# A change to a kernel

A Trainium2 kernel in raw Bass. Each change is traced through the code before it is run; then its result is given, and at the end why.

## The inputs

The reference program's inputs, by name, type and shape:

~~~text
L0_attn_x: float32 [2, 512, 256]
L0_attn_Wq: float32 [3, 256, 256]
L0_attn_Wk: float32 [3, 256, 256]
L0_attn_Wv: float32 [3, 256, 256]
L0_attn_fc_w: float32 [256, 256]
L0_attn_fc_b: float32 [256]
L0_ffn_W_up: float32 [1024, 256]
L0_ffn_W_gate: float32 [1024, 256]
L0_ffn_W_down: float32 [256, 1024]
L1_attn_W_Q: float32 [16, 256, 128]
L1_attn_W_K: float32 [16, 256, 128]
L1_attn_W_V: float32 [16, 256, 128]
L1_attn_W_O: float32 [16, 128, 256]
L1_attn_b_Q: float32 [16, 128]
L1_attn_b_K: float32 [16, 128]
L1_attn_b_V: float32 [16, 128]
L1_attn_b_O: float32 [256]
L1_ffn_weight: float32 [256, 256]
L1_ffn_bias: float32 [256]
~~~

## The kernel

This version passes the check below. Parts that the changes do not touch are left out, as marked.

~~~python
from contextlib import ExitStack
import concourse.bass as bass
from concourse import mybir
F32 = mybir.dt.float32
F32R = mybir.dt.float32r
BF16 = mybir.dt.bfloat16
ALU = mybir.AluOpType
ACT = mybir.ActivationFunctionType
AX = mybir.AxisListType
RADD = bass.bass_isa.ReduceOp.add
P = 128
D = 256
KD = D // P
HALVES = 2
SEQ = 512
CT = SEQ // P
TILES = HALVES * CT
EPS = 1e-5
H0 = 3
WARM = 8
DE = 1024
ECH = DE // P
FFN_STEPS = HALVES * ECH
QUAD = P // CT
V_GROUPS = 3
MOVED = 10
STORES = 16 * 2
LOADS = 16 * CT
H1 = 16
DH = 128
PAIRS = H1 // 2
WINDOWS = 2 * H1
QSCALE = float(1.0 / (DH ** 0.5))
MASKED = 1e30
HIGHEST = 3.0e38
W_COLS = KD * 2 * DH
PACK = 4 * W_COLS
BIASES = 6
QMAX = 127.0
QMIN = -128.0
ROUND = 1.5 * 2.0 ** 23
def build(nc, x, wq0, wk0, wv0, fcT, fcb, wupT, wgateT, wdownT, pack1, bias_all, bo1, qw, qb, out):
    ctx = ExitStack()
    with ctx:
        def sb(name, shape, dt=F32, where=ctx):
            return where.enter_context(nc.sbuf_tensor(name, shape, dt))
        def sem(name):
            return ctx.enter_context(nc.semaphore(name))
        X = sb("X", [P, TILES, D])
        XN = sb("XN", [P, CT, D])
# ... lines 51 to 111 left out
        BT = [sb(f"BT{i}", [P, MOVED, P], F32, memb) for i in range(2)]
        MV = [sb(f"MV{i}", [P, MOVED, P], F32, memb) for i in range(2)]
# ... lines 114 to 117 left out
        XQT = sb("XQT", [P, TILES, KD, P], BF16)
        OUT = sb("OUT", [P, TILES, D])
# ... lines 120 to 125 left out
        SM = sb("SM", [P, 2, SEQ])
        PR = sb("PR", [P, CT, SEQ])
# ... lines 128 to 130 left out
        SIL = sb("SIL", [P, 3, SEQ], F32, memf)
        HID = sb("HID", [P, 3, SEQ], F32, memf)
# ... lines 133 to 136 left out
        Z_lo = [sb(f"Z_lo{i}", [P, 2, SEQ], F32R) for i in range(2)]
        nmax1 = sb("nmax1", [P, CT])
        sum1 = sb("sum1", [P, CT])
        rec1 = sb("rec1", [P, CT])
        xam = sb("xam", [P, TILES])
        xs = sb("xs", [P, TILES])
        xinv = sb("xinv", [P, TILES])
        W_hi = [W_hi0, sb("W_hi1", [P, 3, KD, 2 * DH], F32R)]
        W_lo = [W_lo0, sb("W_lo1", [P, 3, KD, 2 * DH], F32R)]
        WO_hi = [WO_hi0, sb("WO_hi1", [P, 2, D], F32R)]
        WO_lo = [WO_lo0, sb("WO_lo1", [P, 2, D], F32R)]
        turned_dram = nc.dram_tensor("turned_dram", (2, P, MOVED, P), F32, kind="Internal").ap()
        bank = [ctx.enter_context(nc.psum_tensor(f"bank{i}", [P, 512], F32)) for i in range(8)]
        ld_x = [sem(f"ld_x{b}") for b in range(HALVES)]
        ld_qk0 = [sem(f"ld_qk0_{h}") for h in range(H0)]
        ld_v0 = [sem(f"ld_v0_{h}") for h in range(H0)]
        ld_fc, ld_bias, ld_qw = sem("ld_fc"), sem("ld_bias"), sem("ld_qw")
        warm_set = sem("warm_set")
        ld_w = [sem(f"ld_w{i}") for i in range(3)]
        ld_pack = [sem(f"ld_pack{i}") for i in range(4)]
        st_out = sem("st_out")
        table_set = sem("table_set")
        pool_step, consts, masks = sem("pool_step"), sem("consts"), sem("masks")
        ln_stats, ln_aggr, ln_var = sem("ln_stats"), sem("ln_aggr"), sem("ln_var")
        ln_rstd, ln_norm = sem("ln_rstd"), sem("ln_norm")
        xt_psum, xt_hi, xt_lo = sem("xt_psum"), sem("xt_hi"), sem("xt_lo")
        x_biased, x_added = sem("x_biased"), sem("x_added")
        qw_step, qw_diag = sem("qw_step"), sem("qw_diag")
        qw_psum, qw_done = sem("qw_psum"), sem("qw_done")
        pj0_psum, pj0_hi, pj0_done = sem("pj0_psum"), sem("pj0_hi"), sem("pj0_done")
        s0_psum, s0_max, s0_exp = sem("s0_psum"), sem("s0_max"), sem("s0_exp")
        e0_hi, e0_lo, r0 = sem("e0_hi"), sem("e0_lo"), sem("r0")
        o0_psum = sem("o0_psum")
        t_abs, t_sum, t_step, t_neg, t_ready = (sem(n) for n in ("t_abs", "t_sum", "t_step", "t_neg", "t_ready"))
        up_psum, gate_psum, silu_done, prod_done = (sem(n) for n in ("up_psum", "gate_psum", "silu_done", "prod_done"))
        hid_hi, hid_lo, down_done = sem("hid_hi"), sem("hid_lo"), sem("down_done")
        wa_hi, wa_dve, wa_pool = sem("wa_hi"), sem("wa_dve"), sem("wa_pool")
        wb_dve, wb_pool, bias_ready = sem("wb_dve"), sem("wb_pool"), sem("bias_ready")
        ld_bias1 = sem("ld_bias1")
        pj_psum, pj_hi, pj_lo = sem("pj_psum"), sem("pj_hi"), sem("pj_lo")
        s_psum, s_max, s_exp, s_rec, p_norm = (sem(n) for n in ("s_psum", "s_max", "s_exp", "s_rec", "p_norm"))
        t_psum, pt_hi, t_free = sem("t_psum"), sem("pt_hi"), sem("t_free")
        bt_done = sem("bt_done")
        stored = [sem(f"stored{i}") for i in range(2)]
        moved = [sem(f"moved{i}") for i in range(2)]
        mv_hi, mv_lo = sem("mv_hi"), sem("mv_lo")
        z_psum, z_hi, z_free = sem("z_psum"), sem("z_hi"), sem("z_free")
        o_psum, o_free = sem("o_psum"), sem("o_free")
        q_absmax, q_scale, q_inv, q_clip, q_round = (
            sem(n) for n in ("q_absmax", "q_scale", "q_inv", "q_clip", "q_round"))
        q_ready, qt_psum, qt_done, y_psum = (sem(n) for n in ("q_ready", "qt_psum", "qt_done", "y_psum"))
        y_scaled, y_weighted = sem("y_scaled"), sem("y_weighted")
        y_product = sem("y_product")
        y_done = sem("y_done")
        block = ctx.enter_context(nc.Block())
        def steps(text):
            return [(step[0], int(step[1])) for step in text.split()]
        FIRST_MOVED, LAST_MOVED = 0, WINDOWS - 7
        STEADY_PE = (steps("S0 Q0 S1 O0 S2 K1 S3 V2 B0"),
                     steps("S0 Q0 S1 O0 S2 K1 S3 V2 B0"))
        STEADY_ACT = (steps("C3 S0 C2 Q0 S1 C1 C0 S2 K1 S3 V2 B0"),
                      steps("C3 S0 C2 Q0 S1 C1 C0 S2 K1 S3 V2 B0"))
        STEADY_DVE = (steps("S0 U3 S1 Q0 S2 O0 G0 G1 G2 G3 R0 S3 K1 U0 U1 R1 U2 V2 B0"),
                      steps("S0 U3 S1 Q0 S2 O0 G0 G1 G2 G3 R0 S3 K1 U0 U1 R1 U2 V2 B0"))
        EVEN_PE = steps("T0 T1 S0 O0 T2 T3 S1 Q0 S2 O1 K1 A0 S3 V2")
        EVEN_ACT = steps("T0 T1 W2 S0 T2 T3 S1 Q0 S2 K1 A0 S3")
        EVEN_DVE = steps("T0 T1 S0 W2 O0 T2 T3 S1 Q0 S2 O1 R0 K1 S3 A0 R1")
        ODD_PE = steps("T0 T1 S0 Q0 T2 T3 S1 S2 K1 A0 S3 V2")
        ODD_ACT = steps("T0 T1 W2 S0 Q0 T2 T3 S1 S2 K1 A0 S3")
        PE_ORDER = {w: STEADY_PE[w % 2] for w in range(1, LAST_MOVED + 1)} | {
            0: steps("S0 S1 Q0 S2 K1 S3 V2"),
            WINDOWS - 6: steps("T0 T1 S0 O0 S1 T2 T3 Q0 S2 K1 B0 S3 V2 A0"),
            WINDOWS - 5: EVEN_PE,
            WINDOWS - 4: EVEN_PE,
            WINDOWS - 3: ODD_PE,
            WINDOWS - 2: steps("T0 T1 S0 S1 O0 S2 T2 T3 S3 O1"),
            WINDOWS - 1: steps("T0 T1 B0 T2 A0 T3 O0 A1 O1 I0 I1")}
        ACT_ORDER = {w: STEADY_ACT[w % 2] for w in range(1, LAST_MOVED + 1)} | {
            0: steps("W2 S0 S1 Q0 S2 K1 S3 V2"),
            WINDOWS - 6: steps("T0 T1 S0 C3 C2 C1 C0 S1 T2 Q0 S2 T3 K1 B0 S3 A0"),
            WINDOWS - 5: EVEN_ACT,
            WINDOWS - 4: EVEN_ACT,
            WINDOWS - 3: ODD_ACT,
            WINDOWS - 2: steps("T0 T1 S0 S1 T2 S2 T3 W2 S3"),
            WINDOWS - 1: steps("T0 T1 B0 T2 A0 T3 A1 X0 I0 I1")}
        DVE_ORDER = {w: STEADY_DVE[w % 2] for w in range(1, LAST_MOVED)} | {
            0: steps("U3 S0 W2 S1 Q0 S2 R0 S3 K1 U0 U1 R1 U2 V2"),
            LAST_MOVED: steps("S0 U3 S1 Q0 S2 O0 G0 G1 G2 G3 R0 S3 K1 R1 V2 B0"),
            WINDOWS - 6: steps("S0 T0 T1 O0 S1 G3 T2 Q0 S2 T3 R0 K1 B0 S3 R1 A0"),
            WINDOWS - 5: EVEN_DVE,
            WINDOWS - 4: steps("T0 T1 S0 W2 O0 T2 T3 S1 L0 Q0 S2 O1 L1 R0 K1 S3 A0 R1 L2"),
            WINDOWS - 3: steps("T0 T1 S0 W2 N0 Q0 T2 T3 S1 N1 S2 R0 K1 N2 S3 A0 R1 N3"),
            WINDOWS - 2: steps("T0 T1 S0 S1 X0 S2 T2 R0 T3 W2 S3 O0 R1 X1 X2 O1"),
            WINDOWS - 1: steps("T0 T1 B0 T2 A0 T3 X3 O0")}
        ORDERS = {"pe": PE_ORDER, "act": ACT_ORDER, "dve": DVE_ORDER}
        HALF_OF = [b for _ in range(PAIRS - 2) for b in range(HALVES)] + [0, 0, 1, 1]
        PAIR_OF = [p for p in range(PAIRS - 2) for _ in range(HALVES)] + [PAIRS - 2, PAIRS - 1] * 2
        FIRST_GROUP = [PAIR_OF.index(p) for p in range(PAIRS)]
        def place(w):
            return PAIR_OF[w // 2], HALF_OF[w // 2], w % 2
        def loads_v(w):
            return w % 2 == 0 and w // 2 + 1 in FIRST_GROUP[1:]
        def loads_k(w):
            return w % 2 == 1 and (w + 3) // 2 in FIRST_GROUP[1:]
        def loads_o(w):
            if w == WINDOWS - 6:
                return PAIRS - 1
            return PAIR_OF[(w + 1) // 2] if w % 2 == 1 and (w + 1) // 2 in FIRST_GROUP[1:PAIRS - 1] else 0
        def s_bank(w, c):
            return bank[2 + c] if by_dma(w) and by_dma(w - 1) else bank[2 + c % 2]
        def by_dma(w):
            return FIRST_MOVED <= w <= LAST_MOVED
        def moved_blocks(c):
            return slice((0, 1, 3, 6)[c], (1, 3, 6, MOVED)[c])
        def moved_windows(w):
            return max(0, min(w, LAST_MOVED + 1) - FIRST_MOVED)
        def turns(w):
            return CT * (w - moved_windows(w))
        def out_part(w, c):
            if w > LAST_MOVED + 2:
                return w // 2 - (w < WINDOWS - 1), c
            if w == LAST_MOVED + 2:
                return w // 2 - 1, c
            return (w - 3) // 2 if w % 2 else (w - 4) // 2, 1 - w % 2
        def window_work(engine, w):
            for kind, c in ORDERS[engine][w]:
                if w <= 2 and kind == "O":
                    continue
                yield kind, c
        LN_BANKS = {0: (0, 1), 1: (0, 1), 2: (0, 1), 3: (0, 1), 4: (0, 1), 5: (6, 7)}
        GF_USES = 2 * H0
        def y_use(s, j):
            return GF_USES + (j if s == 0 else 2 + 6 * (s - 1) + CT + j)
        def v_use(s, m):
            return GF_USES + 2 + 6 * s + m
        def pj0_bank(use):
            return bank[3 + use % 3]
        QUANTISED = ((0, CT), (CT, CT + 2), (CT + 2, TILES))
        Y_BANKS = (1, 0, 1, 0, 2, 1, 3, 0)
        def q_bank(t, n=1):
            k = (0, 1, 6, 4)[t // 2]
            return bank[k][:].bitcast(BF16)[:, t % 2 * D:(t % 2 + n) * D]
        GROUPS = ((0, CT), (CT, CT + 2), (CT + 2, TILES))
        def out_bank(g, r):
            last_groups = {WINDOWS // 2 - 2: 0, WINDOWS // 2 - 1: 5}
            return bank[last_groups.get(g, 7) if r == 1 else 7]
        def split_mm(pe, dst, a_hi, a_lo, b_hi, b_lo, first, last, share=False):
            pe.matmul(dst, a_hi, b_hi, start=first, stop=False, skip_group_check=share)
            pe.matmul(dst, a_hi, b_lo, start=False, stop=False, skip_group_check=share)
            return pe.matmul(dst, a_lo, b_hi, start=False, stop=last, skip_group_check=share)
        def half_cols(b, c=0, n=CT):
            return slice(b * SEQ + c * P, b * SEQ + (c + n) * P)
        @block.sync
        def _(sp):
            for h in range(H0):
                sp.dma_start(Wk_sb[:, KD * h:KD * (h + 1), :],
                             wk0[h].rearrange("(k p) e -> p k e", p=P)).then_inc(ld_qk0[h], 16)
            sp.dma_start(X[:, 0:CT, :], x[0].rearrange("(c p) d -> p c d", p=P)).then_inc(ld_x[0], 16)
            for h in range(H0):
                sp.dma_start(Wv_sb[:, KD * h:KD * (h + 1), :],
                             wv0[h].rearrange("(k p) e -> p k e", p=P)).then_inc(ld_v0[h], 16)
            sp.dma_start(X[:, CT:TILES, :], x[1].rearrange("(c p) d -> p c d", p=P)).then_inc(ld_x[1], 16)
            for dst, row in ((fcb_bc, fcb), (bo_bc, bo1), (qb_bc, qb)):
                sp.dma_start(dst[:], row.rearrange("(a d) -> a d", a=1).to_broadcast([P, D])).then_inc(ld_bias, 16)
            sp.dma_start(qw_sb[:], qw.rearrange("(k p) d -> p k d", p=P)).then_inc(ld_qw, 16)
            for i, w in enumerate((wupT, wgateT)):
                sp.dma_start(wraw[:, i, :].rearrange("p (k e) -> p k e", k=KD),
                             w.rearrange("(k p) e -> p k e", p=P)).then_inc(ld_w[i], 16)
            sp.dma_start(wraw[:, 2, :].rearrange("p (k d) -> p k d", k=ECH),
                         wdownT.rearrange("(k p) d -> p k d", p=P)).then_inc(ld_w[2], 16)
            def load_part(p, part):
                cols = slice(part * W_COLS, (part + 1) * W_COLS)
                sp.dma_start(stage[:, cols], pack1[p][:, cols]).then_inc(ld_pack[part], 16)
            for part in range(4):
                load_part(0, part)
            sp.dma_start(bias1[:].rearrange("p a b -> p (a b)"), bias_all[:, :]).then_inc(ld_bias1, 16)
            sp.wait_ge(wa_dve, 1)
            load_part(1, 0)
            sp.wait_ge(wa_pool, 2)
            load_part(1, 1)
            load_part(1, 2)
            sp.wait_ge(wb_pool, 1)
            load_part(1, 3)
            for w in range(FIRST_MOVED, LAST_MOVED + 1):
                if w >= FIRST_MOVED + 2:
                    sp.wait_ge(moved[w % 2], LOADS * ((w - FIRST_MOVED) // 2))
                for blocks, turned in ((slice(0, 6), 3), (slice(6, MOVED), 4)):
# ... lines 324 to 329 left out
                for j in range(CT):
                    sp.dma_start(MV[w % 2][j * QUAD:(j + 1) * QUAD, :, :].rearrange("r b (i c) -> r b i c", i=CT),
                                 turned_dram[w % 2].rearrange("(i r) b (j c) -> j r b i c", i=CT, j=CT)[j]
                                 ).then_inc(moved[w % 2], 16)
                q = PAIR_OF[(w + 3) // 2] if loads_k(w) else PAIRS
                if q < PAIRS - 1:
                    sp.wait_ge(wa_dve, q + 1)
                    load_part(q + 1, 0)
                q = PAIR_OF[w // 2 + 1] if loads_v(w) else PAIRS
                if q < PAIRS - 1:
                    sp.wait_ge(wa_pool, 2 * q + 2)
# ... lines 341 to 354 left out
        def _(pe):
            def layernorm_turn(k):
                b = k % 2
                b0, b1 = LN_BANKS[k]
                for c in range(CT):
                    pe.wait_ge(ln_norm, CT * k + c + 1)
                    for j, bk in enumerate((b0, b1)):
                        mm = pe.transpose(bank[bk][:, c * P:(c + 1) * P], XN[:, c, j * P:(j + 1) * P], ident[:])
                mm.then_inc(xt_psum, 1)
# ... lines 364 to 366 left out
            for g in range(GF_USES):
                h = g % H0
                if g < H0:
                    pe.wait_ge(ld_qk0[h], 32)
                else:
                    pe.wait_ge(ld_v0[h], 16)
                    pe.wait_ge(ld_fc, 16)
# ... lines 374 to 379 left out
                for e in range(KD):
                    for d in range(KD):
                        if g < H0:
                            lhs, rhs = Wq_sb[:, KD * h + d, e * P:(e + 1) * P], Wk_sb[:, KD * h + d, :]
                        else:
                            lhs, rhs = Wv_sb[:, KD * h + d, e * P:(e + 1) * P], fcT_sb[:, d, :]
                        mm = pe.matmul(dst[:, e * D:(e + 1) * D], lhs, rhs, start=(d == 0), stop=(d == KD - 1))
                mm.then_inc(pj0_psum, 1)
            def int8_weights():
                pe.wait_ge(qw_diag, 1)
                for j in range(KD):
                    mm = pe.matmul(bank[6][:, j * P:(j + 1) * P], ones[:], diag[:, j, :], start=True, stop=True)
                mm.then_inc(qw_psum, 1)
                pe.wait_ge(qw_diag, 2)
                turned = bank[7][:].bitcast(BF16)
                for o in range(KD):
                    for d in range(KD):
                        mm = pe.transpose(turned[:, d * D + o * P:d * D + (o + 1) * P],
                                          wq_b[:, o, d * P:(d + 1) * P], ident_b[:])
                mm.then_inc(qw_psum, 1)
            def project_y(s):
                b, h = divmod(s, H0)
                pe.wait_ge(xt_lo, 2 * (b + 1))
                for j in range(KD):
                    use = y_use(s, j)
                    pe.wait_ge(pj0_done, use - 2)
                    for k in range(KD):
                        mm = split_mm(pe, pj0_bank(use)[:], GF_hi[:, h, k, j * P:(j + 1) * P],
                                      GF_lo[:, h, k, j * P:(j + 1) * P], XT_hi[:, k, half_cols(b)],
                                      XT_lo[:, k, half_cols(b)], k == 0, k == KD - 1)
                    mm.then_inc(pj0_psum, 1)
            def scores0(s, m):
                b, h = divmod(s, H0)
                i = CT * s + m
                if i >= 3:
                    pe.wait_ge(s0_exp, i - 2)
                if i == 2 * CT:
                    pe.wait_ge(xt_lo, 4)
                for k in range(KD):
                    mm = split_mm(pe, bank[i % 3][:], XT_hi[:, k, half_cols(b, m, 1)], XT_lo[:, k, half_cols(b, m, 1)],
                                  Y_hi[:, k, :], Y_lo[:, k, :], k == 0, k == KD - 1)
                mm.then_inc(s0_psum, 1)
            def values0(s, m):
                b, h = divmod(s, H0)
                use = v_use(s, m)
                pe.wait_ge(pj0_done, use - 2)
                for k in range(KD):
                    mm = split_mm(pe, pj0_bank(use)[:, 0:D], XT_hi[:, k, half_cols(b, m, 1)],
                                  XT_lo[:, k, half_cols(b, m, 1)], GF_hi[:, H0 + h, k, :], GF_lo[:, H0 + h, k, :],
                                  k == 0, k == KD - 1)
                mm.then_inc(pj0_psum, 1)
# ... lines 431 to 446 left out
            for s in range(steps0):
# ... lines 448 to 460 left out
                if s + 1 < steps0:
                    project_y(s + 1)
                    if s == 1:
                        pe.wait_ge(s0_exp, 2 * CT)
                        layernorm_turn(1)
                else:
                    pe.wait_ge(s0_exp, CT * steps0)
                    layernorm_turn(2)
# ... lines 469 to 483 left out
            def down(q):
                b, e = divmod(q, ECH)
                pe.wait_ge(hid_lo, q + 1)
                if e == 0:
                    pe.wait_ge(x_added, CT * (HALVES + b))
                for c in range(CT):
                    dst = bank[6 + c // 2][:, (c % 2) * D:(c % 2 + 1) * D]
                    pe.matmul(dst, HID_hi[:, q % 3, c * P:(c + 1) * P], T_down[:, e, :],
                              start=(e == 0 and c % 2 == 0), stop=False, skip_group_check=True)
                    mm = pe.matmul(dst, HID_lo[:, q % 3, c * P:(c + 1) * P], T_down[:, e, :],
                                   start=False, stop=(e == ECH - 1), skip_group_check=True)
                mm.then_inc(down_done, 1)
# ... lines 496 to 504 left out
            def project_qk(w, which):
                p, b, h = place(w)
                if 3 * w + which >= 2:
                    pe.wait_ge(pj_lo, 3 * w + which - 1)
                for k in range(KD):
                    cols = slice(h * DH, (h + 1) * DH)
                    mm = split_mm(pe, bank[(3 * w + which) % 2][:], W_hi[p % 2][:, which, k, cols],
                                  W_lo[p % 2][:, which, k, cols], XT_hi[:, k, half_cols(b)],
                                  XT_lo[:, k, half_cols(b)], k == 0, k == KD - 1)
                mm.then_inc(pj_psum, 1)
            def project_v(w):
                p, b, part = place(w)
                pe.wait_ge(pj_lo, 3 * w + 1)
                for i in range(2):
                    c = 2 * part + i
                    for k in range(KD):
                        mm = split_mm(pe, bank[(3 * w + 2) % 2][:, i * 2 * DH:(i + 1) * 2 * DH],
                                      XT_hi[:, k, half_cols(b, c, 1)], XT_lo[:, k, half_cols(b, c, 1)],
                                      W_hi[p % 2][:, 2, k, :], W_lo[p % 2][:, 2, k, :], k == 0, k == KD - 1)
                mm.then_inc(pj_psum, 1)
            def scores(w, c):
# ... lines 526 to 528 left out
                if by_dma(w) and by_dma(w - 1):
                    pe.wait_ge(s_max, 4 * w + c - (3 if w > FIRST_MOVED + 1 else 1 if c < 2 else 2))
                elif not (w == 0 and c < 2):
                    pe.wait_ge(s_max, 4 * w + c - 1)
# ... lines 533 to 539 left out
            def turn(w, c):
                pe.wait_ge(p_norm, 4 * w + c + 1)
                if turns(w) > 0 or c > 1:
                    pe.wait_ge(t_free, turns(w) + c - 1)
                for j in range(c + 1):
                    mm = pe.transpose(bank[4 + c % 2][:, j * P:(j + 1) * P], PR[:, c, j * P:(j + 1) * P], ident[:])
                mm.then_inc(t_psum, 1)
            def attend(w):
                g, h = divmod(w, 2)
                if by_dma(w):
                    pe.wait_ge(mv_lo, CT * moved_windows(w + 1))
                else:
                    pe.wait_ge(t_free, turns(w + 1))
                pe.wait_ge(z_free, w + 1)
# ... lines 554 to 562 left out
            def attend_half(r):
                w = WINDOWS - 1
                g, h = divmod(w, 2)
                pe.wait_ge(t_free, turns(w) + 2 + 2 * r)
                for j in range(2 * r + 2):
                    cols = slice(max(2 * r, j) * P, 2 * (r + 1) * P)
                    v = (slice(None), CT * (g % V_GROUPS) + j, slice(h * DH, (h + 1) * DH))
                    mm = split_mm(pe, bank[2 + r][:, cols], V_hi[v], V_lo[v], PT_hi[w % 2][:, j, cols],
                                  PT_lo[w % 2][:, j, cols],
                                  j == 0, j == 2 * r + 1, share=True)
                mm.then_inc(z_psum, 1)
# ... lines 574 to 588 left out
            def int8_turn(t0, t1):
                for t in range(t0, t1):
                    pe.wait_ge(q_ready, t + 1)
                    for k in range(KD):
                        mm = pe.transpose(q_bank(t)[:, k * P:(k + 1) * P], XQ_b[:, t, k * P:(k + 1) * P], ident_b[:])
                    mm.then_inc(qt_psum, 1)
            def int8_product(t0, t1):
                for t in range(t0, t1):
                    pe.wait_ge(qt_done, CT if t < CT else t + 1)
                    if t >= 2:
                        pe.wait_ge(y_scaled, min(t - 1, CT))
                    for k in range(KD):
                        mm = pe.matmul(bank[Y_BANKS[t]][:, 0:D], XQT[:, t, k, :], wqT[:, k, :],
                                       start=(k == 0), stop=(k == KD - 1))
                    mm.then_inc(y_psum, 1)
            def window(w):
                p = PAIR_OF[w // 2]
                for kind, c in window_work("pe", w):
# ... lines 607 to 621 left out
                    elif kind in "QK":
                        q = PAIR_OF[w // 2 + 1]
                        if kind == "K":
                            pe.wait_ge(wa_pool, 2 * q + 1)
                        else:
                            pe.wait_ge(wa_dve, q + 1)
                        if kind == "Q" and w == 0:
# ... lines 629 to 657 left out
        def _(act):
# ... lines 659 to 662 left out
            def layernorm_hi(k):
                b = k % 2
                act.wait_ge(xt_psum, k + 1)
                for j, bk in enumerate(LN_BANKS[k]):
                    act.copy(XT_hi[:, j, half_cols(b)], bank[bk][:]).then_inc(xt_hi, 1)
            for g in range(GF_USES):
                act.wait_ge(pj0_psum, g + 1)
                act.mul(GF_hi[:, g, :, :].rearrange("p k e -> p (k e)"), pj0_bank(g)[:],
                        1.0 / D ** 0.5 if g < H0 else 1.0 / H0).then_inc(pj0_hi, 1)
                if g == H0 + 1:
                    layernorm_hi(0)
            def y_hi(s):
                for j in range(KD):
                    use = y_use(s, j)
                    act.wait_ge(pj0_psum, use + 1)
                    act.copy(Y_hi[:, j, :], pj0_bank(use)[:]).then_inc(pj0_hi, 1)
            y_hi(0)
            for s in range(HALVES * H0):
                def exp0(m):
                    i = CT * s + m
                    act.wait_ge(s0_max, i + 1)
                    if s > 0:
                        act.wait_ge(e0_lo, CT * (s - 1) + m + 1)
                    act.activation(E0[:, m, :], bank[i % 3][:], ACT.Exp, bias=nmax0[:, m:m + 1], scale=1.0,
                                   accum_out=sum0[:, m:m + 1]).then_inc(s0_exp, 1)
                def e_hi(m):
                    act.wait_ge(s0_exp, CT * s + m + 1)
                    act.copy(E0_hi[:, m, :], E0[:, m, :]).then_inc(e0_hi, 1)
                def v_hi(m):
                    use = v_use(s, m)
                    act.wait_ge(pj0_psum, use + 1)
                    act.wait_ge(r0, CT * s + m + 1)
                    act.activation(V0_hi[:, m, :], pj0_bank(use)[:, 0:D], ACT.Copy,
                                   scale=rec0[:, m:m + 1]).then_inc(pj0_hi, 1)
# ... lines 697 to 718 left out
            def silu(q):
                act.wait_ge(up_psum, q + 1)
                if q >= 3:
                    act.wait_ge(prod_done, q - 2)
                act.activation(SIL[:, q % 3, :], bank[2 + q % 2][:], ACT.Silu, scale=tscale[:, 0:1]).then_inc(silu_done, 1)
            def hidden_hi(q):
                act.wait_ge(prod_done, q + 1)
                if q >= 3:
                    act.wait_ge(down_done, q - 2)
                act.copy(HID_hi[:, q % 3, :], HID[:, q % 3, :]).then_inc(hid_hi, 1)
# ... lines 729 to 743 left out
            def project_hi(w, which):
                p, b, h = place(w)
                act.wait_ge(pj_psum, 3 * w + which + 1)
                src = bank[(3 * w + which) % 2][:]
                if which == 2:
                    t0 = CT * (w // 2 % V_GROUPS) + 2 * h
                    ins = act.copy(V_hi[:, t0:t0 + 2, :].rearrange("p t e -> p (t e)"), src)
                else:
                    dst = (Q_hi, K_hi)[which][:, w % 2, :]
                    ins = act.activation(dst, src, ACT.Identity, bias=bias1[:, p, 2 * which + h:2 * which + h + 1],
                                         scale=1.0)
                ins.then_inc(pj_hi, 1)
            def exp1(w, c):
                act.wait_ge(s_max, 4 * w + c + 1)
                act.activation(PR[:, c, 0:(c + 1) * P], SM[:, c % 2, 0:(c + 1) * P], ACT.Exp,
                               bias=nmax1[:, c:c + 1], scale=-1.0, accum_out=sum1[:, c:c + 1]).then_inc(s_exp, 1)
            def probs_hi(w, c):
                act.wait_ge(t_psum, turns(w) + c + 1)
                act.copy(PT_hi[w % 2][:, 0:c + 1, c * P:(c + 1) * P],
                         bank[4 + c % 2][:, 0:(c + 1) * P].rearrange("p (j q) -> p j q", q=P)).then_inc(pt_hi, 1)
            def moved_hi(w, c):
                if c == CT - 1:
                    act.wait_ge(moved[w % 2], LOADS * ((w - FIRST_MOVED) // 2 + 1))
                act.copy(PT_hi[w % 2][:, 0:c + 1, c * P:(c + 1) * P], MV[w % 2][:, moved_blocks(c), :]).then_inc(mv_hi, 1)
            def z_high(w):
                p, b, h = place(w)
                g = w // 2
                act.wait_ge(z_psum, w + 1)
                act.activation(Z_hi[g % 2][:, h, :], bank[6][:], ACT.Identity, bias=bias1[:, p, 4 + h:5 + h],
                               scale=1.0).then_inc(z_hi, 1)
            def z_high_half(r):
                p, b, h = place(WINDOWS - 1)
                g = WINDOWS // 2 - 1
                cols = slice(2 * r * P, 2 * (r + 1) * P)
                act.wait_ge(z_psum, WINDOWS + r)
                act.activation(Z_hi[g % 2][:, h, cols], bank[2 + r][:, cols], ACT.Identity, bias=bias1[:, p, 4 + h:5 + h],
                               scale=1.0).then_inc(z_hi, 1)
            def quantised(g):
                t0, t1 = QUANTISED[g]
                act.wait_ge(q_round, g + 1)
                for t in range(t0, t1, 2):
                    act.activation(XQ_b[:, t:t + 2, :], XQ2[:, t % CT:t % CT + 2, :], ACT.Copy, bias=-ROUND,
                                   scale=1.0).then_inc(q_ready, 2)
            def int8_turned(g):
                for t in range(*QUANTISED[g], 2):
                    act.wait_ge(qt_psum, t + 2)
                    act.copy(XQT[:, t:t + 2, :, :].rearrange("p t k n -> p (t k n)"), q_bank(t, 2)).then_inc(qt_done, 2)
# ... lines 791 to 799 left out
            def scale_tokens():
                act.wait_ge(q_scale, 1)
                for t in range(CT):
                    act.wait_ge(y_psum, t + 1)
                    act.activation(OUT[:, t, :], bank[Y_BANKS[t]][:, 0:D], ACT.Copy,
                                   scale=xs[:, t:t + 1]).then_inc(y_scaled, 1)
# ... lines 806 to 838 left out
        def _(pool):
# ... lines 840 to 850 left out
            def rstd(k, c0=0, c1=CT):
                pool.wait_ge(ln_var, k + 1 + (c0 > 0))
                pool.tensor_tensor(ln_rs[:, c0:c1], ln_ve[:, c0:c1], neg_half[:, c0:c1], ALU.pow).then_inc(ln_rstd, 1)
            def add_bias(k, bias, c0=0, c1=CT):
                b = k % 2
                pool.wait_ge(ln_norm, CT * k + c1)
                for c in range(c0, c1):
                    t = CT * b + c
                    pool.tensor_tensor(X[:, t, :], X[:, t, :], bias[:], ALU.add).then_inc(x_biased, 1)
# ... lines 860 to 873 left out
            def split_a(p, i):
                pool.wait_ge(wa_hi, 3 * p + i + 1)
                pool.tensor_tensor(W_lo[p % 2][:, i, :, :].rearrange("p k e -> p (k e)"),
                                   stage[:, i * W_COLS:(i + 1) * W_COLS],
                                   W_hi[p % 2][:, i, :, :].rearrange("p k e -> p (k e)"), ALU.subtract).then_inc(wa_pool, 1)
            def split_b(p):
                pool.wait_ge(wb_dve, p + 1)
                pool.tensor_tensor(WO_lo[p % 2][:].rearrange("p h o -> p (h o)"), stage[:, 3 * W_COLS:4 * W_COLS],
                                   WO_hi[p % 2][:].rearrange("p h o -> p (h o)"), ALU.subtract).then_inc(wb_pool, 1)
# ... lines 883 to 896 left out
            def normalise(w, part):
                pool.wait_ge(s_rec, 2 * w + part + 1)
                if part == 0:
                    pool.tensor_tensor(PR[:, 0, 0:P], PR[:, 0, 0:P], rec1[:, 0:1].to_broadcast([P, P]),
                                       ALU.mult).then_inc(p_norm, 1)
                    for c in range(1, CT - 1):
                        pool.tensor_scalar(PR[:, c, 0:(c + 1) * P], PR[:, c, 0:(c + 1) * P], rec1[:, c:c + 1], 1.0,
                                           ALU.mult, ALU.mult).then_inc(p_norm, 1)
                else:
                    pool.tensor_tensor(PR[:, CT - 1, 0:P], PR[:, CT - 1, 0:P],
                                       rec1[:, CT - 1:CT].to_broadcast([P, P]), ALU.mult)
                    pool.tensor_scalar(PR[:, CT - 1, P:SEQ], PR[:, CT - 1, P:SEQ], rec1[:, CT - 1:CT], 1.0,
                                       ALU.mult, ALU.mult).then_inc(p_norm, 1)
            def moved_low(w):
                for c in reversed(range(CT)):
                    pool.wait_ge(mv_hi, CT * moved_windows(w) + CT - c)
                    pool.tensor_tensor(PT_lo[w % 2][:, 0:c + 1, c * P:(c + 1) * P], MV[w % 2][:, moved_blocks(c), :],
                                       PT_hi[w % 2][:, 0:c + 1, c * P:(c + 1) * P], ALU.subtract).then_inc(mv_lo, 1)
# ... lines 915 to 943 left out
        def _(dve):
            def ln_statistics(k, c0=0, c1=CT):
                b = k % 2
                for c in range(c0, c1):
                    dve.bn_stats(ln_st[:, c, :], X[:, CT * b + c, :]).then_inc(ln_stats, 1)
            def ln_variance(k, c0=0, c1=CT):
                dve.wait_ge(ln_stats, CT * k + c1)
                for c in range(c0, c1):
                    dve.bn_aggr(ln_mv[:, c, :], ln_st[:, c, :]).then_inc(ln_aggr, 1)
                dve.wait_ge(ln_aggr, CT * k + c1)
                dve.tensor_scalar(ln_ve[:, c0:c1], ln_mv[:, c0:c1, 1], EPS, None, ALU.add).then_inc(ln_var, 1)
            def ln_normalise(k, c0=0, c1=CT, part=0):
                b = k % 2
                dve.wait_ge(ln_rstd, k + 1 + part)
                for c in range(c0, c1):
                    dve.tensor_scalar(XN[:, c, :], X[:, CT * b + c, :], ln_mv[:, c, 0:1], ln_rs[:, c:c + 1],
                                      ALU.subtract, ALU.mult).then_inc(ln_norm, 1)
            def layernorm_lo(k, signals=(xt_lo, xt_lo)):
                b = k % 2
                for j, bk in enumerate(LN_BANKS[k]):
                    dve.wait_ge(xt_hi, 2 * k + j + 1)
                    dve.tensor_tensor(XT_lo[:, j, half_cols(b)], bank[bk][:], XT_hi[:, j, half_cols(b)],
                                      ALU.subtract).then_inc(signals[j], 1)
            def int8_weights(step):
# ... lines 968 to 983 left out
                elif step == 3:
# ... lines 985 to 987 left out
                    dve.tensor_scalar(wq_b[:], qw_sb[:], ROUND, None, ALU.subtract).then_inc(qw_diag, 1)
                else:
                    dve.wait_ge(qw_psum, 1)
                    dve.tensor_copy(ws_bc[:], bank[6][:, 0:D]).then_inc(qw_done, 1)
# ... lines 992 to 995 left out
            for g in range(GF_USES):
                dve.wait_ge(pj0_hi, g + 1)
                dve.scalar_tensor_tensor(GF_lo[:, g, :, :].rearrange("p k e -> p (k e)"), pj0_bank(g)[:],
                                         1.0 / D ** 0.5 if g < H0 else 1.0 / H0,
                                         GF_hi[:, g, :, :].rearrange("p k e -> p (k e)"),
                                         ALU.mult, ALU.subtract).then_inc(pj0_done, 1)
# ... lines 1002 to 1014 left out
            def y_low(s):
                for j in range(KD):
                    use = y_use(s, j)
                    acts[0] += 1
                    dve.wait_ge(pj0_hi, acts[0])
                    dve.tensor_tensor(Y_lo[:, j, :], pj0_bank(use)[:], Y_hi[:, j, :],
                                      ALU.subtract).then_inc(pj0_done, 1)
            def max0(s, m):
                i = CT * s + m
                dve.wait_ge(s0_psum, i + 1)
                dve.tensor_reduce(nmax0[:, m:m + 1], bank[i % 3][:], AX.X, ALU.max, negate=True).then_inc(s0_max, 1)
            def after_exp0(s, m):
                i = CT * s + m
                dve.wait_ge(s0_exp, i + 1)
                dve.reciprocal(rec0[:, m:m + 1], sum0[:, m:m + 1]).then_inc(r0, 1)
            def v_low(s, m):
                use = v_use(s, m)
                acts[0] += 1
                dve.wait_ge(pj0_hi, acts[0])
                dve.scalar_tensor_tensor(V0_lo[:, m, :], pj0_bank(use)[:, 0:D], rec0[:, m:m + 1], V0_hi[:, m, :],
                                         ALU.mult, ALU.subtract).then_inc(pj0_done, 1)
            def ternary_abs(i):
                dve.wait_ge(ld_w[i], 16)
                dve.tensor_reduce(w_abs[:, i:i + 1], wraw[:, i, :], AX.X, ALU.add,
                                  apply_absolute_value=True).then_inc(t_abs, 1)
            def ternary_scales():
                dve.wait_ge(t_sum, 1)
                dve.tensor_scalar(tscale[:], w_sum[:], 1.0 / (DE * D), 1e-8, ALU.mult, ALU.add).then_inc(t_step, 1)
                dve.wait_ge(t_step, 1)
                dve.tensor_scalar(thalf[:], tscale[:], 0.5, None, ALU.mult)
                dve.tensor_scalar(tnhalf[:], tscale[:], -0.5, None, ALU.mult)
                dve.tensor_scalar(gdscale[:], tscale[:, 1:2], tscale[:, 2:3], None, ALU.mult).then_inc(t_step, 1)
            def ternary(i, dst):
                dve.wait_ge(t_step, 2)
                if i > 0:
                    dve.wait_ge(t_ready, i)
                dve.tensor_scalar(tneg[:], wraw[:, i, :], tnhalf[:, i:i + 1], None, ALU.is_lt).then_inc(t_neg, 1)
                dve.wait_ge(t_neg, i + 1)
                dve.scalar_tensor_tensor(dst, wraw[:, i, :], thalf[:, i:i + 1], tneg[:], ALU.is_gt,
                                         ALU.subtract).then_inc(t_ready, 1)
            def add_half(b, stage_no, scalar=None):
                if stage_no == 0:
                    dve.wait_ge(x_biased, CT * (b + 1))
                for c in range(CT):
                    t = CT * b + c
                    src = bank[6 + c // 2][:, (c % 2) * D:(c % 2 + 1) * D]
                    if scalar is None:
                        dve.tensor_tensor(X[:, t, :], src, X[:, t, :], ALU.add).then_inc(x_added, 1)
                    else:
                        dve.scalar_tensor_tensor(X[:, t, :], src, scalar, X[:, t, :], ALU.mult,
                                                 ALU.add).then_inc(x_added, 1)
                dve.wait_ge(x_added, CT * (HALVES * stage_no + b + 1))
# ... lines 1067 to 1121 left out
            def load_a(p, part):
                raw = stage[:, part * W_COLS:(part + 1) * W_COLS]
                high = W_hi[p % 2][:, part, :, :].rearrange("p k e -> p (k e)")
                low = W_lo[p % 2][:, part, :, :].rearrange("p k e -> p (k e)")
                dve.wait_ge(ld_pack[part], 16 * p + 16)
                if part == 0:
                    dve.tensor_scalar(high, raw, -QSCALE, None, ALU.mult).then_inc(wa_hi, 1)
                    dve.wait_ge(wa_hi, 3 * p + 1)
                    dve.scalar_tensor_tensor(low, raw, -QSCALE, high, ALU.mult, ALU.subtract).then_inc(wa_dve, 1)
                else:
                    dve.tensor_copy(high, raw).then_inc(wa_hi, 1)
            def scale_bias():
                dve.wait_ge(ld_bias1, 16)
                dve.tensor_scalar(bias1[:, :, 0:2], bias1[:, :, 0:2], -QSCALE, None, ALU.mult).then_inc(bias_ready, 1)
            def load_b(p):
                dve.wait_ge(ld_pack[3], 16 * p + 16)
                dve.tensor_copy(WO_hi[p % 2][:].rearrange("p h o -> p (h o)"),
                                stage[:, 3 * W_COLS:4 * W_COLS]).then_inc(wb_dve, 1)
# ... lines 1140 to 1174 left out
            def project_lo(w, which):
# ... lines 1176 to 1178 left out
                if which == 2:
                    t0 = CT * (w // 2 % V_GROUPS) + 2 * h
                    low, high = (v[:, t0:t0 + 2, :].rearrange("p t e -> p (t e)") for v in (V_lo, V_hi))
                    ins = dve.tensor_tensor(low, src, high, ALU.subtract)
                else:
                    hi, lo = ((Q_hi, Q_lo), (K_hi, K_lo))[which]
                    ins = dve.scalar_tensor_tensor(lo[:, w % 2, :], src, bias1[:, p, 2 * which + h:2 * which + h + 1],
                                                   hi[:, w % 2, :], ALU.add, ALU.subtract)
                ins.then_inc(pj_lo, 1)
            def max1(w, c):
                dve.wait_ge(masks, 1)
                dve.wait_ge(s_psum, 4 * w + c + 1)
                if not (isinstance(w, int) and w == 0 and c < 2):
                    dve.wait_ge(s_exp, 4 * w + c - 1)
                n = (c + 1) * P
                dve.tensor_tensor_reduce(SM[:, c % 2, 0:n], s_bank(w, c)[:, 0:n], causal[:, SEQ - n:SEQ], 1.0,
                                         HIGHEST, ALU.add, ALU.min, nmax1[:, c:c + 1]).then_inc(s_max, 1)
            def recip1(w, part):
                c0, c1 = ((0, CT - 1), (CT - 1, CT))[part]
                dve.wait_ge(s_exp, 4 * w + c1)
                dve.reciprocal(rec1[:, c0:c1], sum1[:, c0:c1]).then_inc(s_rec, 1)
            def probs_lo(w, c):
                dve.wait_ge(pt_hi, turns(w) + c + 1)
                dve.tensor_tensor(PT_lo[w % 2][:, 0:c + 1, c * P:(c + 1) * P],
                                  bank[4 + c % 2][:, 0:(c + 1) * P].rearrange("p (j q) -> p j q", q=P),
                                  PT_hi[w % 2][:, 0:c + 1, c * P:(c + 1) * P], ALU.subtract).then_inc(t_free, 1)
            def turn_blocks(w, c):
                dve.wait_ge(p_norm, 4 * w + c + 1)
                if c == 0 and w >= FIRST_MOVED + 2:
                    dve.wait_ge(stored[w % 2], STORES * ((w - FIRST_MOVED) // 2))
                dve.transpose(BT[w % 2][:, moved_blocks(c), :],
                              PR[:, c, 0:(c + 1) * P].rearrange("p (j q) -> p j q", q=P)).then_inc(bt_done, 1)
            def z_low(w):
                p, b, h = place(w)
                g = w // 2
                dve.wait_ge(z_hi, w + 1)
                dve.scalar_tensor_tensor(Z_lo[g % 2][:, h, :], bank[6][:], bias1[:, p, 4 + h:5 + h], Z_hi[g % 2][:, h, :], ALU.add,
                                         ALU.subtract).then_inc(z_free, 1)
            def z_low_half(r):
                p, b, h = place(WINDOWS - 1)
                g = WINDOWS // 2 - 1
                cols = slice(2 * r * P, 2 * (r + 1) * P)
                dve.wait_ge(z_hi, WINDOWS + r)
                dve.scalar_tensor_tensor(Z_lo[g % 2][:, h, cols], bank[2 + r][:, cols], bias1[:, p, 4 + h:5 + h],
                                         Z_hi[g % 2][:, h, cols], ALU.add, ALU.subtract).then_inc(z_free, 1)
            def add_out(g, r):
                dve.wait_ge(o_psum, 2 * g + r + 1)
                rows = X[:, CT * HALF_OF[g] + 2 * r:CT * HALF_OF[g] + 2 * r + 2, :].rearrange("p t d -> p (t d)")
                dve.tensor_tensor(rows, out_bank(g, r)[:], rows, ALU.add).then_inc(o_free, 1)
            project_lo(0, 0)
            project_lo(0, 1)
            dve.wait_ge(down_done, FFN_STEPS)
            add_half(1, 1, gdscale[:, 0:1])
            max1(0, 0)
            max1(0, 1)
            project_lo(0, 2)
            ln_statistics(5)
            ln_variance(5)
            project_lo(1, 0)
            max1(0, 2)
            dve.wait_ge(xt_psum, 5)
            ln_normalise(5)
            project_lo(1, 1)
            recip1(0, 0)
            max1(0, 3)
            recip1(0, 1)
            for c in range(CT - 1):
                turn_blocks(0, c)
            def token_absmax(g):
                t0, t1 = GROUPS[g]
                dve.wait_ge(ln_norm, CT * 6 + t1)
                dve.tensor_reduce(xam[:, t0:t1], XN[:, t0 % CT:t0 % CT + t1 - t0, :], AX.X, ALU.max,
                                  apply_absolute_value=True).then_inc(q_absmax, 1)
            def token_scale(g):
                t0, t1 = GROUPS[g]
                dve.wait_ge(q_absmax, g + 1)
                dve.tensor_scalar(xs[:, t0:t1], xam[:, t0:t1], 1.0 / QMAX, 1e-12, ALU.mult, ALU.max).then_inc(q_scale, 1)
            def token_inverse(g):
                t0, t1 = GROUPS[g]
                dve.wait_ge(q_scale, g + 1)
                dve.reciprocal(xinv[:, t0:t1], xs[:, t0:t1]).then_inc(q_inv, 1)
            def clip_above(g):
                dve.wait_ge(q_inv, g + 1)
                if g == 1:
                    dve.wait_ge(q_round, 1)
                for t in range(*GROUPS[g]):
                    c = t % CT
                    last = dve.tensor_scalar(XQ1[:, c, :], XN[:, c, :], xinv[:, t:t + 1], QMAX, ALU.mult, ALU.min)
                last.then_inc(q_clip, 1)
            def clip_below(g):
                t0, t1 = GROUPS[g]
                c = slice(t0 % CT, t0 % CT + t1 - t0)
                dve.wait_ge(q_clip, g + 1)
                if g == 1:
                    dve.wait_ge(q_ready, CT)
                dve.tensor_scalar(XQ2[:, c, :], XQ1[:, c, :], QMIN, ROUND, ALU.max, ALU.add).then_inc(q_round, 1)
            def dequantise(g):
                for t in range(*GROUPS[g]):
                    dve.wait_ge(y_psum, t + 1)
                    dve.scalar_tensor_tensor(OUT[:, t, :], bank[Y_BANKS[t]][:, 0:D], xs[:, t:t + 1], ws_bc[:],
                                             ALU.mult, ALU.mult).then_inc(y_product, 1)
            def finish(g):
                for t in range(*GROUPS[g]):
                    dve.wait_ge(*((y_weighted, t + 1) if t < CT else (y_product, t + 1 - CT)))
                    dve.wait_ge(x_biased, 2 * TILES + t + 1)
                    dve.tensor_tensor(OUT[:, t, :], OUT[:, t, :], X[:, t, :], ALU.add).then_inc(y_done, 1)
            b0_quantise = (token_absmax, token_scale, token_inverse, clip_above, clip_below)
            def window(w):
                for kind, c in window_work("dve", w):
                    if kind == "T":
                        probs_lo(w, c)
                    elif kind == "S":
                        max1(w + 1, c)
                        if c == 1 and w == 0:
                            load_b(0)
                    elif kind == "R":
                        recip1(w + 1, c)
                    elif kind == "U":
                        turn_blocks(w + 1 if c < CT - 1 else w, c)
                    elif kind == "A" and w < WINDOWS - 1:
                        z_low(w)
                    elif kind == "A":
                        z_low_half(c)
                    elif kind == "B":
                        z_low(w - 1)
                    elif kind == "O":
                        if w == 3:
                            dve.wait_ge(x_biased, 2 * TILES)
                        add_out(*out_part(w, c))
                    elif kind in "QKV":
                        project_lo(w + 2, c)
                    elif kind == "W":
                        if w == 0:
                            layernorm_lo(5, (z_free, o_free))
                        project_lo(w + 1, c)
                    elif kind == "L" and c < 2:
                        dve.wait_ge(o_free, WINDOWS - 4 + c)
                        ln_statistics(6, 2 * c, 2 * c + 2)
                    elif kind == "L":
                        ln_variance(6)
                    elif kind == "N":
                        ln_normalise(6, c, c + 1)
                    elif kind == "G" and c < 3 and loads_k(w):
                        load_a(PAIR_OF[(w + 3) // 2], c)
                    elif kind == "G" and c == 3 and loads_o(w):
                        load_b(loads_o(w))
                    elif kind == "X":
                        b0_quantise[c](0)
            for w in range(WINDOWS):
                window(w)
            last_group = WINDOWS // 2 - 1
            dve.wait_ge(o_free, WINDOWS)
            ln_statistics(7, 0, 2)
            ln_variance(7, 0, 2)
            z_low_half(1)
            clip_below(0)
            ln_normalise(7, 0, 2)
            token_absmax(1)
            add_out(last_group, 1)
            token_scale(1)
            dve.wait_ge(o_free, WINDOWS + 1)
            ln_statistics(7, 2, CT)
            token_inverse(1)
            ln_variance(7, 2, CT)
            clip_above(1)
            ln_normalise(7, 2, CT, 1)
            clip_below(1)
            token_absmax(2)
            token_scale(2)
            token_inverse(2)
            clip_above(2)
            clip_below(2)
            finish(0)
            for g in (1, 2):
                dequantise(g)
                finish(g)
def kernel(**inputs):
    import numpy as np
    import concourse.bacc as bacc
    from concourse.bass_utils import run_bass_kernel_spmd
    def arr(name):
        return np.ascontiguousarray(inputs[name])
    def by_pair(w):
        w = w.reshape(PAIRS, 2, KD, P, DH).transpose(0, 3, 2, 1, 4)
        return w.reshape(PAIRS, P, W_COLS)
    wo = arr("L1_attn_W_O").reshape(PAIRS, 2, DH, D).transpose(0, 2, 1, 3).reshape(PAIRS, P, W_COLS)
# ... lines 1365 to 1378 left out
    aps = [nc.dram_tensor(n, a.shape, mybir.dt.from_np(a.dtype), kind="ExternalInput").ap() for n, a in arrays.items()]
    out = nc.dram_tensor("out", (HALVES, SEQ, D), F32, kind="ExternalOutput").ap()
# ... lines 1381 to 1383 left out
~~~

## The check

Each version is built for the chip and then run in the instruction-level simulator with its race detector on. The run must end, and the outputs must be finite and agree with the reference within bounds. A version can fail by a data race, a semaphore race, a deadlock, NaN or inf, wrong values, a read of memory that it has not written, or a refusal by the build. The simulator fills memory that was never written with NaN and refuses most reads of bytes that still belong to an earlier tile.

## Change 1, to the kernel above

~~~diff
--- before.py
+++ after.py
@@ -194,10 +194,10 @@
         FIRST_MOVED, LAST_MOVED = 0, WINDOWS - 7
         STEADY_PE = (steps("S0 Q0 S1 O0 S2 K1 S3 V2 B0"),
                      steps("S0 Q0 S1 O0 S2 K1 S3 V2 B0"))
-        STEADY_ACT = (steps("C3 S0 C2 Q0 S1 C1 C0 S2 K1 S3 V2 B0"),
-                      steps("C3 S0 C2 Q0 S1 C1 C0 S2 K1 S3 V2 B0"))
-        STEADY_DVE = (steps("S0 U3 S1 Q0 S2 O0 G0 G1 G2 G3 R0 S3 K1 U0 U1 R1 U2 V2 B0"),
-                      steps("S0 U3 S1 Q0 S2 O0 G0 G1 G2 G3 R0 S3 K1 U0 U1 R1 U2 V2 B0"))
+        STEADY_ACT = (steps("S0 C3 C2 Q0 S1 C1 C0 S2 K1 S3 V2 B0"),
+                      steps("S0 C3 C2 Q0 S1 C1 C0 S2 K1 S3 V2 B0"))
+        STEADY_DVE = (steps("S0 Z0 U2 U3 W2 S1 Q0 S2 O0 G0 G1 G2 G3 R0 S3 K1 U0 U1 R1"),
+                      steps("S0 Z0 U2 U3 W2 S1 Q0 S2 O0 G0 G1 G2 G3 R0 S3 K1 U0 U1 R1"))
         EVEN_PE = steps("T0 T1 S0 O0 T2 T3 S1 Q0 S2 O1 K1 A0 S3 V2")
         EVEN_ACT = steps("T0 T1 W2 S0 T2 T3 S1 Q0 S2 K1 A0 S3")
         EVEN_DVE = steps("T0 T1 S0 W2 O0 T2 T3 S1 Q0 S2 O1 R0 K1 S3 A0 R1")
@@ -220,9 +220,9 @@
             WINDOWS - 2: steps("T0 T1 S0 S1 T2 S2 T3 W2 S3"),
             WINDOWS - 1: steps("T0 T1 B0 T2 A0 T3 A1 X0 I0 I1")}
         DVE_ORDER = {w: STEADY_DVE[w % 2] for w in range(1, LAST_MOVED)} | {
-            0: steps("U3 S0 W2 S1 Q0 S2 R0 S3 K1 U0 U1 R1 U2 V2"),
-            LAST_MOVED: steps("S0 U3 S1 Q0 S2 O0 G0 G1 G2 G3 R0 S3 K1 R1 V2 B0"),
-            WINDOWS - 6: steps("S0 T0 T1 O0 S1 G3 T2 Q0 S2 T3 R0 K1 B0 S3 R1 A0"),
+            0: steps("U2 U3 S0 W2 S1 Q0 S2 R0 S3 K1 U0 U1 R1"),
+            LAST_MOVED: steps("S0 Z0 U2 U3 W2 S1 Q0 S2 O0 G0 G1 G2 G3 R0 S3 K1 R1"),
+            WINDOWS - 6: steps("S0 Z0 W2 T0 T1 O0 S1 G3 T2 Q0 S2 T3 R0 K1 B0 S3 R1 A0"),
             WINDOWS - 5: EVEN_DVE,
             WINDOWS - 4: steps("T0 T1 S0 W2 O0 T2 T3 S1 L0 Q0 S2 O1 L1 R0 K1 S3 A0 R1 L2"),
             WINDOWS - 3: steps("T0 T1 S0 W2 N0 Q0 T2 T3 S1 N1 S2 R0 K1 N2 S3 A0 R1 N3"),
@@ -260,7 +260,7 @@
             return (w - 3) // 2 if w % 2 else (w - 4) // 2, 1 - w % 2
         def window_work(engine, w):
             for kind, c in ORDERS[engine][w]:
-                if w <= 2 and kind == "O":
+                if w <= 2 and kind == "O" or w < 2 and kind == "Z":
                     continue
                 yield kind, c
         LN_BANKS = {0: (0, 1), 1: (0, 1), 2: (0, 1), 3: (0, 1), 4: (0, 1), 5: (6, 7)}
@@ -1242,8 +1242,8 @@
             recip1(0, 0)
             max1(0, 3)
             recip1(0, 1)
-            for c in range(CT - 1):
-                turn_blocks(0, c)
+            turn_blocks(0, 0)
+            turn_blocks(0, 1)
             def token_absmax(g):
                 t0, t1 = GROUPS[g]
                 dve.wait_ge(ln_norm, CT * 6 + t1)
@@ -1294,13 +1294,15 @@
                     elif kind == "R":
                         recip1(w + 1, c)
                     elif kind == "U":
-                        turn_blocks(w + 1 if c < CT - 1 else w, c)
+                        turn_blocks(w + 1 if c < 2 else w, c)
                     elif kind == "A" and w < WINDOWS - 1:
                         z_low(w)
                     elif kind == "A":
                         z_low_half(c)
                     elif kind == "B":
                         z_low(w - 1)
+                    elif kind == "Z":
+                        z_low(w - 2)
                     elif kind == "O":
                         if w == 3:
                             dve.wait_ge(x_biased, 2 * TILES)
~~~

### Trace

1. Diff, in order.
 - `STEADY_ACT`: `S0` (exp1) moves ahead of `C3 C2` (moved_hi).
 - `STEADY_DVE`: `U2` moves from the end of a window to beside `U3` in the next. The closing `V2` becomes an early `W2`, and the closing `B0` an early `Z0`. Touches BT, PR, V_lo, Z_lo, banks 0, 1 and 6, `bt_done`, `pj_lo`, `z_free`.
 - `DVE_ORDER` at 0, LAST_MOVED (32 - 7 = 25) and 26: the same moves at both ends.
 - `window_work`: drops `Z` for w < 2.
 - Prologue: only `turn_blocks(0, 0)` and `(0, 1)`.
 - DVE `window`: `U` maps c < 2 to w+1, otherwise w. The new `Z` calls `z_low(w - 2)`.

2. Is each block turned once, in order? Prologue: (0,0), (0,1). Window 0: (0,2), (0,3), (1,0), (1,1). Window 1: (1,2), (1,3), (2,0), (2,1). Window 24 ends with (25,0), (25,1). Window 25 does (25,2), (25,3) and has no U0/U1. `bt_done` still climbs in window order and, within a window, in c order. The SP waits on it lie in lines left out, but their pairs `3` and `4` keep their meaning. Closed by the sequence itself.

3. Is each V low part made once? Prologue `project_lo(0, 2)`; window 0 W2 gives (1,2); window 1 gives (2,2); window 25 gives (26,2); window 26's new W2 gives (27,2); EVEN_DVE at 27 gives (28,2). `pj_lo` order in window w is (w+1,2), (w+2,0), (w+2,1), so the count still means 3w+which+1.
 Do PE waits meet it? Q0 in PE window w is `project_qk(w+2, 0)`, needing 3w+5, which is (w+1,1), from the DVE's previous window. K1 needs 3w+6, which is this window's W2, early on the DVE. V2 needs 3w+7, which is Q0's low part. W2's own source comes from PE and ACT V2 of window w-1. No cycle.

4. `z_low`: window 2 gives 0, window 3 gives 1, window 25 gives 23; window 26 gives 24 by `Z0`, 25 by `B0` and 26 by `A0`. None is missed or doubled. `z_free` starts at 1 from `layernorm_lo(5, (z_free, o_free))`, so after Z0 of window w it is w.
 PE `B0` there is attend(w-1), whose `pe.wait_ge(z_free, w + 1)` asks for w. Window 2: 2 and 2. Window 26: 26 and 26. Bank 6 is therefore not rewritten before the delayed read. The delayed read also follows ACT's read, by `dve.wait_ge(z_hi, w + 1)`.

5. Could Z0 stall the DVE for ever? `z_low(w-2)` needs ACT's B0 in window w-1, hence PE attend(w-2) in w-1, hence `mv_lo` of w-2, hence moved_hi(w-2) in ACT window w-1, hence the DMA after U3 in DVE window w-2. All of that precedes DVE window w. The Pool's window order is left out, but nothing in this chain asks it for a later window's DVE result. For O0 in window 3, group 0 needs z_low(0) and z_low(1); Z0 does the latter ahead of S1, and PE O0 comes after PE S1. The DVE's S2 needs PE S2, behind O0, and Z0 already stands ahead of S2. The wait inside project_out is left out. At window 27, group 12 needs z_low(25), done in 26. No loop.

6. PR[:, 2] is now read one window later. Can exp1(w+1, 2) overwrite it first? Exp waits `act.wait_ge(s_max, 4 * w + c + 1)`, reached only by max1(w+1, 2), which is S2, after U2 on the DVE. The Trainium skill's PSUM page calls the VectorE queue strict FIFO, and the VectorE page says the next op does not start until the pipe empties, apart from unheld overlap. S1, Q0 or W2 also stand between the transpose and S2, and max1(w+1, 2) additionally waits for `s_exp` from exp1(w+1, 0). In window 0, U2 and U3 precede every S. Column 3 keeps U3 ahead of S3.

7. rec1: may recip1(w+1, 0) overwrite columns 0 to 2 while the Pool still normalises w? U2 waits `p_norm` for 4w+3, U3 for 4w+4, and both precede R0 in window w. Closed. For sum1, exp1(w+1, 0) on ACT now runs earlier, but its `s_max` comes from S0 in window w, after R0 and R1 of window w-1. PR[:, 0] had its turn in U0 of w-1, also before S0.

8. ACT reorder: does S0 ahead of C3 make a wait cycle? exp1(w+1, 0) needs DVE S0, which needs PE S0 and exp1(w, 2): both earlier. C3 then waits on `moved`, which needs U3(w-1), in DVE window w-1. S1 waits for DVE S1, now behind Z0, U2, U3 and W2; U2 and U3 need normalise(w, 0) and (w, 1), fed by R0 and R1 of window w-1. No loop. PT_hi[(w-1)%2] is free at C3, since ACT passed z_high(w-3) in window w-2.

9. MV[w%2] is reloaded for w after the DMA stores; are readers of w-2 finished? SP lines 324 to 329 are left out. A printed chain exists anyway if SP waits on the fourth turn: U3(w) follows Z0 = z_low(w-2), which implies attend(w-2), hence all `mv_lo` and `mv_hi` of w-2. Formerly the closing B0 of w-1 gave this; Z0 ahead of U2 and U3 keeps it. BT itself waits for `stored[w % 2]` at c == 0, still the first turn of a window.

10. V_lo readers: attend(w-1) at PE B0 in window w reads a group reaching at most to window w, so (w,2), made in DVE window w-1. PE K1, earlier in that window, waited for (w+1,2). First trip: attend(0) needs (1,2); PE K1 in window 0 waited for `pj_lo` 6, exactly that. The slot being overwritten belongs to a group three earlier, long attended.
 Z_lo[g%2] is written later than before; project_out of g-2 ended at window 2g, and z_low(2g) now comes at 2g+2, after its add_out.

11. Window 26: DVE S0 needs PE S0 after T0, T1, whose turns need no `t_free` because turns(26) = 0. Z0 and W2 need ACT's B0 and V2 of window 25. PE T2 needs `t_free` 1, from T0, still ahead of its DVE need. PE B0 needs z_free 26, from Z0. Closed.

12. No new operand, space or instruction form appears; all moved calls keep their shapes. The riskiest access is the MV reload together with the late read of bank 6: Z0 ahead of U3 and attend's `z_free` wait cover them. The counts agree at both ends and no cycle was found, so a pass is expected, with residual doubt only in the lines left out.

Verdict before the run: it passes the check (chance of passing: 88 in 100).

### Result

The version passed the check.

## Why change 1 passed

A near version deadlocked:

~~~text
DeadlockException: Deadlock detected!
simulate(): machine quiescent with 31 timeline(s) still parked — deadlock:
  core 0 I-3665: parked on SemWait { wait: SyncWait { sync_type: semaphore, id: 184, ant_name: Some("mv_lo"), wait_mode: sem_ge_imm, wait_value: Some(104), wait_reg: None }, receive_overhead_ns: 12 }
  core 0 I-396: parked on SemWait { wait: SyncWait { sync_type: semaphore, id: 178, ant_name: Some("bt_done"), wait_mode: sem_ge_imm, wait_value: Some(104), wait_reg: None }, receive_overhead_ns: 0 }
[cut]
~~~

From that version to this one:

~~~diff
--- before.py
+++ after.py
@@ -222,5 +222,5 @@
         DVE_ORDER = {w: STEADY_DVE[w % 2] for w in range(1, LAST_MOVED)} | {
             0: steps("U2 U3 S0 W2 S1 Q0 S2 R0 S3 K1 U0 U1 R1"),
-            LAST_MOVED: steps("S0 Z0 U3 W2 S1 Q0 S2 O0 G0 G1 G2 G3 R0 S3 K1 R1"),
+            LAST_MOVED: steps("S0 Z0 U2 U3 W2 S1 Q0 S2 O0 G0 G1 G2 G3 R0 S3 K1 R1"),
             WINDOWS - 6: steps("S0 Z0 W2 T0 T1 O0 S1 G3 T2 Q0 S2 T3 R0 K1 B0 S3 R1 A0"),
             WINDOWS - 5: EVEN_DVE,
~~~

In this change the easiest place to break is the last turned window, 25. `U2` now means `turn_blocks(w, 2)`, because the map became `w + 1 if c < 2 else w`, so window 24 no longer turns (25,2). Formerly `c < CT - 1` sent it to w+1, and a bare `U3` at `LAST_MOVED` sufficed. Now the line `LAST_MOVED: steps("S0 Z0 U2 U3 W2 ...` must do both.

Each of the 26 windows makes four `bt_done` increments: 104. The near version lacked only that `U2`, so it stops at 103. Its message shows a wait for `bt_done` 104, likely SP's fourth-turn wait for window 25 (SP's wait lines are left out). It also shows `mv_lo` 104, which is `CT * moved_windows(26)` in `attend(25)`: without the last loads, `moved_hi` and then `moved_low` cannot finish. The deciding rule comes from the code: a monotone count must receive every increment that its waits name.

The delayed `z_low` is covered too. After `Z0` of window w, `z_free` is w, and the next `attend(w - 1)` waits for exactly w, so bank 6 is not rewritten early. `Z0` ahead of `U3` also keeps the old order between attend of w-2 and the turn that leads to reloading MV. Chip behaviour: not run.

The trace in hindsight. The forecast was right. Step 2 decided it: "Window 25 does (25,2), (25,3) and has no U0/U1", the exact turn that the near version omitted; steps 4 and 9 closed the late bank 6 read and the MV reload. Recounting 3w+5, 3w+6 and 3w+7 for `pj_lo`, w for `z_free`, 4w+3 and 4w+4 for `p_norm`, and turns(26) = 0 gives the same values. Steps 2 and 9 leaned on SP's left-out store waits, step 5 on the left-out Pool order and project_out. The pass settles those doubts for the simulator only.

To carry over. When a software-pipelined step moves across a window boundary, list the steps done in the prologue, the first window and the last window, and check that the semaphore's final count reaches the largest value waited for.
